# Mixture-of-experts block loop: skipping the second half of short blocks, reordered block steps, plus routing read straight from PSUM and an earlier start of the first projection

A Trainium2 kernel in raw Bass, reviewed for correctness before it was run.

## The reference

~~~python
import numpy as np
import jax
import jax.numpy as jnp
def _softmax(x, axis=-1):
    return jax.nn.softmax(x, axis=axis)
def _gelu(x):
    return jax.nn.gelu(x, approximate=True)
def _silu(x):
    return jax.nn.silu(x)
def _sigmoid(x):
    return jax.nn.sigmoid(x)
def _layernorm(x, axis=-1, eps=1e-05):
    m = jnp.mean(x, axis=axis, keepdims=True)
    v = jnp.var(x, axis=axis, keepdims=True)
    return (x - m) / jnp.sqrt(v + eps)
def _scatter_add(tgt, idx, src, axis=0):
    return tgt.at[idx].add(src)
def _segment_sum(src, seg, n):
    return jax.ops.segment_sum(src, seg, n)
kernel_name = 'mk_seq_postln_d1_jaxref_r4_2bd950'
def setup_inputs(seed: int=0):
    np.random.seed(seed)
    _w = jnp.asarray
    def _L0_attn_setup():
        import jax, jax.numpy as jnp
        import numpy as np
        import math
        B, T, C = (32, 64, 256)
        LAYER_ID, NUM_LAYERS = (12, 24)
        NEG_INF = -1e+38
        def wkv(time_decay, time_first, k, v):
            w = -jnp.exp(time_decay)
            u = time_first
            kT = jnp.swapaxes(k, 0, 1)
            vT = jnp.swapaxes(v, 0, 1)
            def step(carry, kv):
                p, q, o = carry
                kt, vt = kv
                no = jnp.maximum(o, u + kt)
                A = jnp.exp(o - no)
                Bc = jnp.exp(u + kt - no)
                y = (A * p + Bc * vt) / (A * q + Bc)
                no2 = jnp.maximum(w + o, kt)
                A2 = jnp.exp(w + o - no2)
                B2 = jnp.exp(kt - no2)
                return ((A2 * p + B2 * vt, A2 * q + B2, no2), y)
            init = (jnp.zeros((k.shape[0], k.shape[2]), k.dtype), jnp.zeros((k.shape[0], k.shape[2]), k.dtype), jnp.full((k.shape[0], k.shape[2]), NEG_INF, k.dtype))
            _, yT = jax.lax.scan(step, init, (kT, vT))
            return jnp.swapaxes(yT, 0, 1)
        key = jax.random.key(seed)
        ks = jax.random.split(key, 5)
        x = jax.random.normal(ks[0], (B, T, C), dtype=jnp.float32)
        r01 = LAYER_ID / (NUM_LAYERS - 1)
        r10 = 1.0 - LAYER_ID / NUM_LAYERS
        h = jnp.arange(C, dtype=jnp.float32)
        time_decay = -5.0 + 8.0 * (h / (C - 1)) ** (0.7 + 1.3 * r01)
        tf = (jnp.arange(C) + 1) % 3 - 1
        time_first = jnp.full((C,), math.log(0.3), jnp.float32) + 0.5 * tf.astype(jnp.float32)
        xr = (jnp.arange(C, dtype=jnp.float32) / C)[None, None, :]
        time_mix_k = xr ** r10
        time_mix_v = xr ** r10 + 0.3 * r01
        time_mix_r = xr ** (0.5 * r10)
        s = 1.0 / math.sqrt(C)
        Wk = jax.random.normal(ks[1], (C, C), jnp.float32) * s
        Wv = jax.random.normal(ks[2], (C, C), jnp.float32) * s
        Wr = jax.random.normal(ks[3], (C, C), jnp.float32) * s
        Wo = jax.random.normal(ks[4], (C, C), jnp.float32) * s
        return {'x': x, 'time_decay': time_decay, 'time_first': time_first, 'time_mix_k': time_mix_k, 'time_mix_v': time_mix_v, 'time_mix_r': time_mix_r, 'Wk': Wk, 'Wv': Wv, 'Wr': Wr, 'Wo': Wo}
    _L0_attn_in = _L0_attn_setup()
    def _L0_ffn_setup():
        import jax, jax.numpy as jnp
        import numpy as np
        D_MODEL, D_FF, N_EXPERTS, TOP_K = (256, 1024, 8, 2)
        B, S = (2, 512)
        key = jax.random.key(seed)
        ks = jax.random.split(key, 7)
        scale = 0.02
        return {'x': jax.random.normal(ks[0], (B, S, D_MODEL), dtype=jnp.float32), 'W1': jax.random.normal(ks[1], (N_EXPERTS, D_MODEL, D_FF), dtype=jnp.float32) * scale, 'b1': jnp.zeros((N_EXPERTS, D_FF), dtype=jnp.float32), 'W2': jax.random.normal(ks[2], (N_EXPERTS, D_FF, D_MODEL), dtype=jnp.float32) * scale, 'b2': jnp.zeros((N_EXPERTS, D_MODEL), dtype=jnp.float32), 'Wg': jax.random.normal(ks[3], (D_MODEL, N_EXPERTS), dtype=jnp.float32) * scale, 'bg': jnp.zeros((N_EXPERTS,), dtype=jnp.float32)}
    _L0_ffn_in = _L0_ffn_setup()
    _d = {'L0_attn_x': _L0_attn_in['x'], 'L0_attn_time_decay': _L0_attn_in['time_decay'], 'L0_attn_time_first': _L0_attn_in['time_first'], 'L0_attn_time_mix_k': _L0_attn_in['time_mix_k'], 'L0_attn_time_mix_v': _L0_attn_in['time_mix_v'], 'L0_attn_time_mix_r': _L0_attn_in['time_mix_r'], 'L0_attn_Wk': _L0_attn_in['Wk'], 'L0_attn_Wv': _L0_attn_in['Wv'], 'L0_attn_Wr': _L0_attn_in['Wr'], 'L0_attn_Wo': _L0_attn_in['Wo'], 'L0_ffn_W1': _L0_ffn_in['W1'], 'L0_ffn_b1': _L0_ffn_in['b1'], 'L0_ffn_W2': _L0_ffn_in['W2'], 'L0_ffn_b2': _L0_ffn_in['b2'], 'L0_ffn_Wg': _L0_ffn_in['Wg'], 'L0_ffn_bg': _L0_ffn_in['bg']}
    _x0 = _d['L0_attn_x']
    _d['L0_attn_x'] = jax.random.normal(jax.random.fold_in(jax.random.key(seed), 1), (2, 2048, 256), dtype=_x0.dtype)
    del _x0
    return _d
def reference(L0_attn_x, L0_attn_time_decay, L0_attn_time_first, L0_attn_time_mix_k, L0_attn_time_mix_v, L0_attn_time_mix_r, L0_attn_Wk, L0_attn_Wv, L0_attn_Wr, L0_attn_Wo, L0_ffn_W1, L0_ffn_b1, L0_ffn_W2, L0_ffn_b2, L0_ffn_Wg, L0_ffn_bg):
    def _L0_attn_ref(x, time_decay, time_first, time_mix_k, time_mix_v, time_mix_r, Wk, Wv, Wr, Wo):
        import jax, jax.numpy as jnp
        import numpy as np
        import math
        B, T, C = (32, 64, 256)
        LAYER_ID, NUM_LAYERS = (12, 24)
        NEG_INF = -1e+38
        def wkv(time_decay, time_first, k, v):
            w = -jnp.exp(time_decay)
            u = time_first
            kT = jnp.swapaxes(k, 0, 1)
            vT = jnp.swapaxes(v, 0, 1)
            def step(carry, kv):
                p, q, o = carry
                kt, vt = kv
                no = jnp.maximum(o, u + kt)
                A = jnp.exp(o - no)
                Bc = jnp.exp(u + kt - no)
                y = (A * p + Bc * vt) / (A * q + Bc)
                no2 = jnp.maximum(w + o, kt)
                A2 = jnp.exp(w + o - no2)
                B2 = jnp.exp(kt - no2)
                return ((A2 * p + B2 * vt, A2 * q + B2, no2), y)
            init = (jnp.zeros((k.shape[0], k.shape[2]), k.dtype), jnp.zeros((k.shape[0], k.shape[2]), k.dtype), jnp.full((k.shape[0], k.shape[2]), NEG_INF, k.dtype))
            _, yT = jax.lax.scan(step, init, (kT, vT))
            return jnp.swapaxes(yT, 0, 1)
        xx = jnp.pad(x, ((0, 0), (1, 0), (0, 0)))[:, :-1, :]
        xk = x * time_mix_k + xx * (1.0 - time_mix_k)
        xv = x * time_mix_v + xx * (1.0 - time_mix_v)
        xr = x * time_mix_r + xx * (1.0 - time_mix_r)
        k = jnp.einsum('btc,dc->btd', xk, Wk)
        v = jnp.einsum('btc,dc->btd', xv, Wv)
        r = jnp.einsum('btc,dc->btd', xr, Wr)
        sr = jax.nn.sigmoid(r)
        rwkv = sr * wkv(time_decay, time_first, k, v)
        return jnp.einsum('btc,dc->btd', rwkv, Wo)
    def _L0_ffn_ref(x, W1, b1, W2, b2, Wg, bg):
        import jax, jax.numpy as jnp
        import numpy as np
        D_MODEL, D_FF, N_EXPERTS, TOP_K = (256, 1024, 8, 2)
        B, S = (2, 512)
        Bx, Sx, d = x.shape
        E = W1.shape[0]
        logits = jnp.einsum('bsd,de->bse', x, Wg) + bg
        topk_scores, topk_idx = jax.lax.top_k(logits, TOP_K)
        topk_scores = jax.nn.softmax(topk_scores, axis=-1)
        tokens = x.reshape(-1, d)
        idx_flat = topk_idx.reshape(-1, TOP_K)
        sc_flat = topk_scores.reshape(-1, TOP_K)
        comb = (jax.nn.one_hot(idx_flat, E, dtype=x.dtype) * sc_flat[..., None]).sum(axis=1)
        h = jnp.einsum('td,edf->etf', tokens, W1) + b1[:, None, :]
        even = (jnp.arange(E) % 2 == 0)[:, None, None]
        a = jnp.where(even, jax.nn.gelu(h, approximate=False), jax.nn.silu(h))
        y = jnp.einsum('etf,efd->etd', a, W2) + b2[:, None, :]
        out = jnp.einsum('te,etd->td', comb, y)
        return out.reshape(Bx, Sx, d)
    x = L0_attn_x
    x = _layernorm(x + _L0_attn_ref(x, L0_attn_time_decay, L0_attn_time_first, L0_attn_time_mix_k, L0_attn_time_mix_v, L0_attn_time_mix_r, L0_attn_Wk, L0_attn_Wv, L0_attn_Wr, L0_attn_Wo), axis=-1)
    x = _layernorm(x + _L0_ffn_ref(x, L0_ffn_W1, L0_ffn_b1, L0_ffn_W2, L0_ffn_b2, L0_ffn_Wg, L0_ffn_bg), axis=-1)
    return x
_drawn_inputs = setup_inputs
def setup_inputs(seed=0):
    import zlib
    import numpy as np
    out = dict(_drawn_inputs(seed))
    spreads = {'L0_ffn_b1': (0.0, 0.325), 'L0_ffn_b2': (0.0, 0.1), 'L0_ffn_bg': (0.0, 0.1)}
    factors = {}
    for name, (base, spread) in spreads.items():
        noise = np.random.default_rng([zlib.crc32(name.encode()), seed]).standard_normal(out[name].shape)
        drawn = base * np.exp(spread * noise) if base else spread * noise
        out[name] = jnp.asarray(drawn.astype(out[name].dtype))
    for name, factor in factors.items():
        out[name] = (out[name] * factor).astype(out[name].dtype)
    return out
~~~

## The kernel before

This version passed the check below.

Parts that the change does not touch are left out, as marked.

~~~python
from contextlib import ExitStack, nullcontext
import numpy as np
import concourse.bass as bass
from concourse import mybir
ALU = mybir.AluOpType
ACT = mybir.ActivationFunctionType
AX = mybir.AxisListType
F32 = mybir.dt.float32
F32R = mybir.dt.float32r
I32 = mybir.dt.int32
U32 = mybir.dt.uint32
P = 128
class Step:
    def __init__(self, m, off, every, count, stop=0):
        self.m, self.off, self.every, self.count, self.stop = m, off, every, count, stop
    def __add__(self, k):
        return Step(self.m, self.off + k, self.every, self.count, self.stop)
    def __sub__(self, k):
        return self + -k
    @property
    def fixed(self):
        return self.m is None
# ... lines 23 to 43 left out
def build(nc, x, decay, first, mix_k, mix_v, mix_r, wkT, wvT, wrT, woT, w1, b1, w2, b2, wgT, bg, out):
    B, T, C = x.shape
    E, _, F = w1.shape
    CC = C // P
    TC = 256
    NCH = T // TC
    TH = TC // P
    J = B * TH
    N = B * TC
    W = CC * N
    TOKENS = B * T
    BLK = 256
    BH = BLK // P
    BLOCKS = (2 * TOKENS + E * (BLK - 1)) // BLK
    ALWAYS = 2 * TOKENS // BLK
    REGION = TOKENS + BLK
    DUMMY = E * REGION
    REC = C + 1
    NOWHERE = 1 << 20
    FC = F // P
    PIECES = T // P
    RING = 4
    W1E, W2E = CC * F, FC * C
    WE = W1E + W2E
    LOWEST = -1e38
    EPS = 1e-5
    xs = nc.dram_tensor("records_dram", (DUMMY + BLK, REC), F32, kind="Internal").ap()
    ys = nc.dram_tensor("expert_out_dram", (2 * TOKENS, C), F32, kind="Internal").ap()
    x1d = nc.dram_tensor("x1_dram", (B, T, C), F32, kind="Internal").ap()
    with ExitStack() as ctx:
        def sb(name, shape, dt=F32, where=ctx):
            return where.enter_context(nc.sbuf_tensor(name, shape, dt))
        def sem(name):
            return ctx.enter_context(nc.semaphore(name))
# ... lines 78 to 105 left out
        RECS = J * 2 * REC
# ... lines 107 to 110 left out
        past_s = sb("past_s", [1, BLOCKS, E])
        past_e = sb("past_e", [1, BLOCKS, E])
        tile_row = sb("tile_row", [1, BLOCKS])
        row_f = sb("row_f", [1, BLOCKS])
        ex_f = sb("ex_f", [1, BLOCKS])
        real_f = sb("real_f", [1, BLOCKS])
        row_t = sb("row_t", [1, BLOCKS], I32)
        ex_t = sb("ex_t", [1, BLOCKS], I32)
        par_t = sb("par_t", [1, BLOCKS], I32)
        var_e = sb("var_e", [P, J])
        rstd = sb("rstd", [P, 2, J])
        shift = sb("shift", [P, 2, J])
        neg_mean = sb("neg_mean", [P, J])
        stats = sb("stats", [P, J, 6])
        mv = sb("mv", [P, J, 2])
        phase_a = ExitStack()
        sb("w_slot0_place", [P, 2 * WE], F32, phase_a)
        xin = [sb(f"xin{n}", [P, B, TH, C], F32, phase_a) for n in range(2)]
        xres = [sb(f"xres{n}", [P, B, TH, C], F32, phase_a) for n in range(2)]
# ... lines 130 to 148 left out
        den = sb("den", [P, CC, B, TC], F32, phase_a)
        r0 = sb("r0", [P, CC, B, TC], F32, phase_a)
        newton = sb("newton", [P, CC, B, TC], F32, phase_a)
        mixed = newton
        wraw = [s_buf, A1, B1]
        wscaled = [num, den, r0]
        const_rows = sb("const_rows", [5 * CC, P], F32, phase_a)
        b1_rows = sb("b1_rows", [E * FC, P], F32, phase_a)
        x1T = sb("x1T", [P, CC, N], F32, phase_a)
        lg = sb("lg", [P, J, E], F32, phase_a)
        m8 = sb("m8", [P, J, 8], F32, phase_a)
        i8 = sb("i8", [P, J, 8], U32, phase_a)
        idxf = sb("idxf", [P, J, 2], F32, phase_a)
        hot = sb("hot", [P, J, 2, E], F32, phase_a)
        seen = sb("seen", [P, E], F32, phase_a)
        newly = sb("newly", [P, E], F32, phase_a)
        picks = sb("picks", [P, J, E], F32, phase_a)
        rank = sb("rank", [P, J, E], F32, phase_a)
        spread = sb("spread", [P, J, 2, E], F32, phase_a)
        slot_f = sb("slot_f", [P, J, 2], F32, phase_a)
        slot_i = [sb(f"slot_i{n}", [P, J * 2], I32, phase_a) for n in range(2)]
        def ps(name, shape, where):
            return where.enter_context(nc.psum_tensor(name, shape, F32))
# ... lines 172 to 227 left out
        x1_out = [sem(f"x1_out{n}") for n in range(2)]
        table, table_done, pads_out = sem("table"), sem("table_done"), sem("pads_out")
        bias_in, hi_done, weights_ready = sem("bias_in"), sem("hi_done"), sem("weights_ready")
        bias1_in, bias1_turned, bias1_done = sem("bias1_in"), sem("bias1_turned"), sem("bias1_done")
        rec_in = [sem(f"rec_in{n}") for n in range(RING)]
        y_out = [sem(f"y_out{n}") for n in range(RING)]
        tx_done, txh_done, txl_done = sem("tx_done"), sem("txh_done"), sem("txl_done")
        mm1_done, act_done = sem("mm1_done"), sem("act_done")
        aTh_done, aTl_done = sem("aTh_done"), sem("aTl_done")
        mm2_done, y_done = sem("mm2_done"), sem("y_done")
        exp_done, score_done = sem("exp_done"), sem("score_done")
        yy_in = [sem(f"yy_in{n}") for n in range(RING)]
        res_out = [sem(f"res_out{n}") for n in range(RING)]
        xx_in, y2_done, c_sum2 = sem("xx_in"), sem("y2_done"), sem("c_sum2")
        c_sum, c_bn, c_mv, c_var, c_rstd, c_res = (sem(n) for n in ("c_sum", "c_bn", "c_mv", "c_var", "c_rstd", "c_res"))
        BG = 16
        REC_DMAS = 2 * J * 16
        ROUTE1, ROUTE2 = 2 * J + 4, 6
        def chunks(eng, body):
            plain = lambda n: Step(None, n, 2, NCH)
            for n in range(-2, 2):
                body(plain(n))
            with eng.Fori(1, NCH // 2 - 1) as m:
                body(Step(m, 0, 2, NCH))
                body(Step(m, 1, 2, NCH))
            for n in range(NCH - 2, NCH + 2):
                body(plain(n))
        LAST = ALWAYS // RING * RING
# ... lines 256 to 264 left out
        def blocks_in_use(eng):
            return eng.value_load(ends[0:1, E - 1:E], min_val=ALWAYS, max_val=BLOCKS)
        def if_used(eng, used, u):
            return eng.If(used > u.number) if u.largest >= ALWAYS else nullcontext()
        def pieces(eng, body):
# ... lines 270 to 282 left out
        def load_chunk(sp, to, ap, i, done):
            for b in range(B):
                sp.dma_start(to[:, b], ap[b, bass.ds(i.number * TC, TC), :].rearrange("(h p) c -> p h c", p=P)).then_inc(done, 16)
        def store_chunk(sp, ap, i, rows, done):
            for b in range(B):
                sp.dma_start(ap[b, bass.ds(i.number * TC, TC), :].rearrange("(h p) c -> p h c", p=P), rows[:, b]).then_inc(done, 16)
        def phase_b_may_start(eng):
            eng.wait_ge(table_done, 1)
# ... lines 291 to 490 left out
        def _(pe):
            pe.wait_ge(made2, 7 + NCH)
            pe.wait_ge(consts_in, 5 * 16)
            pe.transpose(small_ps[:, 256:256 + 5 * CC], const_rows[:], ident[0:5 * CC, 0:5 * CC]).then_inc(consts_turned, 1)
            def turn_biases():
                pe.wait_ge(bias1_in, 16)
                pe.wait_ge(setup_dve, 1)
                pe.transpose(small_ps[:, 256:256 + E * FC], b1_rows[:], ident[0:E * FC, 0:E * FC]).then_inc(bias1_turned, 1)
            def transpose_x(c):
                pe.wait_ge(xin_in[c.slot], c.turn(16 * B, 16 * B))
                after(pe, xl_done, (c - 1).upto(CC + 1))
                if (c - 4).exists:
                    pe.wait_ge(x1T_out, (c - 4).upto(CC))
                for cc in range(CC):
                    for j in range(J):
                        ins = pe.transpose(xT_ps[:, cc, j * P:(j + 1) * P],
                                           xin[c.slot][:, j // TH, j % TH, cc * P:(cc + 1) * P], ident[:])
                    ins.then_inc(xT_done, 1)
            def project(c, mat, oc, out_ps):
                terms = [(cc, now, a, b) for cc in range(CC) for now in range(2)
# ... lines 511 to 516 left out
            def out_project(c, b):
                for h in range(TH):
                    for cc in range(CC):
                        ins = pe.matmul(wo_ps[:, h, :], mixed[:, cc, b, h * P:(h + 1) * P], wo[:, cc, :],
                                        start=cc == 0, stop=cc == CC - 1)
                ins.then_inc(wo_done, 1)
            def score_rows(c):
                if c.exists:
# ... lines 525 to 527 left out
                    for j in range(J):
                        for cc in range(CC):
                            ins = pe.matmul(lg_ps[:, j, :], x1T[:, cc, j * P:(j + 1) * P], wg[:, cc, :],
                                            start=False, stop=j == J - 1 and cc == CC - 1)
                    ins.then_inc(lg_done, 1)
            def step(i):
                for n in range(CC):
                    c = i + 1
                    if c.exists:
                        if n == 0:
                            if c.fixed and c.number == 0:
                                pe.wait_ge(w_lo, 2)
                            pe.wait_ge(xl_done, c.upto(CC + 1))
                        after(pe, gate_out, i.upto(CC, n + 1))
                        project(c, 0, n, vr_ps[n][:]).then_inc(vr_done, 1)
                    c = i - 2
                    if c.exists and n == CC - 1:
                        pe.wait_ge(x1_done, c.upto(J))
                        for cc in range(CC):
                            for j in range(J):
                                ins = pe.transpose(xT_ps[:, cc, j * P:(j + 1) * P],
                                                   rec[c.slot][:, j, 0, cc * P:(cc + 1) * P], ident[:])
                            ins.then_inc(x1T_done, 1)
                for n in range(CC):
                    c = i + 1
                    if c.exists:
                        pe.wait_ge(v_out, c.upto(CC, n + 1))
                        project(c, 1, n, vr_ps[n][:]).then_inc(vr_done, 1)
                    if n == 0:
                        if not i.fixed or i.number < NCH:
                            score_rows(i - 2)
                        if (i + 2).exists:
                            transpose_x(i + 2)
                    c = i - 1
                    if c.exists:
                        if n == 0:
# ... lines 564 to 575 left out
                if c.exists:
                    pe.wait_ge(route, c.upto(ROUTE1))
                    pe.matmul(rank_ps, before[:], picks[:], start=True, stop=False)
                    for j in range(J - 1):
# ... lines 580 to 582 left out
                    if c.fixed and c.number == NCH - 1:
                        pe.wait_ge(slots, c.upto(ROUTE2, 4))
                        pe.matmul(cnt_ps, ones[:], seen[:], start=True, stop=True).then_inc(cnt_done, 1)
                c = i + 1
                if c.exists:
                    if c.fixed and c.number == 0:
                        pe.wait_ge(w_lo, 3)
                    after(pe, d2_done, i.upto(1))
                    for oc in range(CC):
# ... lines 592 to 594 left out
            def product1(t, s):
                for b in range(FC // 2):
                    after(pe, act_done, (t - 1).upto(FC, 2 * b + 2))
                    for f in range(2):
                        terms = [(cc, part, a) for cc in range(CC) for part, a in ((0, xTh), (0, xTl), (1, xTh))]
                        for k, (cc, part, xpart) in enumerate(terms):
                            off = cc * F + (2 * b + f) * P
                            ins = pe.matmul(hT_ps[b][:, f, :], wx[:, s, part, off:off + P], xpart[t.slot % 2][:, cc, :],
                                            start=k == 0, stop=k == len(terms) - 1)
                    ins.then_inc(mm1_done, 1)
            def product2(t, s):
                for h in range(BH):
                    after(pe, y_done, (t - 1).upto(BH, h + 1))
                    terms = [(fc, a, b) for fc in range(FC) for a, b in ((aTh, 0), (aTh, 1), (aTl, 0))]
                    for k, (fc, apart, part) in enumerate(terms):
                        off = W1E + fc * C
                        ins = pe.matmul(y_ps[h], apart[t.slot % 2][:, fc, h * P:(h + 1) * P], wx[:, s, part, off:off + C],
                                        start=k == 0, stop=k == len(terms) - 1)
                    ins.then_inc(mm2_done, 1)
            used = blocks_in_use(pe)
            def block_step(t):
                u = t + 1
                if u.exists:
                    with if_used(pe, used, u):
                        expert = pe.value_load(ex_t[0:1, bass.ds(u.number, 1)], min_val=0, max_val=E - 1)
                        slot = expert % 2
                        pe.wait_ge(txl_done, u.upto(1))
                        pe.wait_ge(weights_ready, expert + 1)
                        with pe.If(slot == 0):
                            product1(u, 0)
                        with pe.Else():
                            product1(u, 1)
                u = t + 2
                if u.exists:
                    with if_used(pe, used, u):
                        pe.wait_ge(rec_in[u.slot], u.turn(16, 16))
                        after(pe, txl_done, (u - 1).upto(1))
                        for cc in range(CC):
                            for h in range(BH):
                                ins = pe.transpose(xT2_ps[:, cc, h * P:(h + 1) * P], recs[u.slot][:, h, cc * P:(cc + 1) * P], ident[:])
                        ins.then_inc(tx_done, 1)
                if t.exists:
                    with if_used(pe, used, t):
                        slot = pe.value_load(par_t[0:1, bass.ds(t.number, 1)], min_val=0, max_val=1)
                        pe.wait_ge(aTl_done, t.upto(FC // 2))
                        with pe.If(slot == 0):
                            product2(t, 0)
                        with pe.Else():
                            product2(t, 1)
            blocks(pe, block_step)
        @block.scalar
        def _(act):
            act.wait_ge(setup_dve, 1)
            act.activation(decay_c, decay_c, ACT.Exp).then_inc(setup_act, 1)
            def upper_weights(n):
                act.wait_ge(scaled[n], 2 * CC)
                act.activation(wq[:, n, :, 0, :, :], wscaled_of(n), ACT.Copy).then_inc(w_hi, 1)
            upper_weights(0)
# ... lines 653 to 657 left out
            def step(i):
# ... lines 659 to 714 left out
                if c.exists:
                    act.wait_ge(rstd_done, c.upto(1))
                    act.wait_ge(rec_out[c.slot], c.turn(REC_DMAS, BG))
                    act.wait_ge(x1_out[c.slot], c.turn(B * 16, BG))
                    for j in range(J):
                        act.activation(rec[c.slot][:, j, 0, 0:C], xres[c.slot][:, j // TH, j % TH, :], ACT.Identity,
# ... lines 721 to 730 left out
            def load_records(u):
                row = act.value_load(row_t[0:1, bass.ds(u.number, 1)], min_val=0, max_val=DUMMY)
                act.dma_start(recs[u.slot][:], xs[bass.ds(row, BLK), :].rearrange("(h p) c -> p h c", p=P)).then_inc(rec_in[u.slot], 16)
            load_records(Step(None, 0, RING, BLOCKS))
            act.wait_ge(score_done, 1)
            act.activation(score_t[:, :, 0:1], score_t[:, :, 0:1], ACT.Exp).then_inc(exp_done, 1)
            def activate(u, expert, func):
                for b in range(FC // 2 + 1):
                    if b < FC // 2:
                        act.wait_ge(mm1_done, u.upto(FC // 2, b + 1))
                        after(act, aTl_done, (u - 1).upto(FC // 2, b + 1))
                        for f in range(2):
                            act.activation(act_T[0][:, 2 * b + f, :], hT_ps[b][:, f, :], func,
                                           bias=b1_c[:, bass.ds(expert * FC + (2 * b + f), 1)]).then_inc(act_done, 1)
                    if b > 0:
                        act.wait_ge(act_done, u.upto(FC, 2 * b))
                        after(act, mm2_done, (u - 2).upto(BH))
                        act.activation(aTh[u.slot % 2][:, 2 * b - 2:2 * b, :], act_T[0][:, 2 * b - 2:2 * b, :], ACT.Copy).then_inc(aTh_done, 1)
            used = blocks_in_use(act)
            def block_step(t):
                u = t + 3
                if u.exists:
                    with if_used(act, used, u):
                        after(act, txl_done, (u - RING).upto(1))
                        load_records(u)
                u = t + 1
# ... lines 757 to 764 left out
            def second_outputs(i):
                act.wait_ge(yy_in[i.slot], i.turn(16, 16))
                after(act, c_sum2, (i - RING).upto(1))
                flat = score[:].rearrange("p n k -> p (n k)")
                for b in range(B):
                    act.activation(y2[i.slot][:, b, :], yy[i.slot][:, b, C:2 * C], ACT.Copy,
                                   scale=flat[:, bass.ds(column(i, b, 1), 1)]).then_inc(y2_done, 1)
            def out_step(i):
                second_outputs(i)
                if (i - 2).exists:
                    normalise(i - 2)
            def normalise(i):
                act.wait_ge(c_rstd, i.upto(1))
                if (i - RING).exists:
                    act.wait_ge(res_out[i.slot], i.turn(16))
                for b in range(B):
                    act.activation(res[i.slot][:, b, :], zz[i.slot][:, b, :], ACT.Identity,
                                   bias=shift_c[i.slot][:, b:b + 1], scale=rstd_c[i.slot][:, b:b + 1]).then_inc(c_res, 1)
                act.wait_ge(c_res, i.upto(B))
                act.dma_start(out[:, bass.ds(i.number * P, P), :].rearrange("b p c -> p b c"), res[i.slot][:]).then_inc(res_out[i.slot], 16)
            pieces(act, out_step)
            for n in range(PIECES - 2, PIECES):
                normalise(Step(None, n, RING, PIECES))
        @block.vector
        def _(dve):
            dve.wait_ge(consts_turned, 1)
            dve.tensor_copy(consts_c[:], small_ps[:, 256:256 + 5 * CC]).then_inc(setup_dve, 1)
            dve.wait_ge(setup_dve, 1)
            dve.tensor_scalar(unmix_c[:], mix_c, -1.0, 1.0, ALU.mult, ALU.add).then_inc(setup_dve, 1)
            dve.wait_ge(setup_dve, 2)
            scale_matrix(dve, 0)
# ... lines 796 to 799 left out
            def finish_setup():
                lower_weights(1)
                lower_weights(2)
                dve.wait_ge(setup_act, 1)
                dve.tensor_scalar(decay_c, decay_c, -1.0, None, ALU.mult).then_inc(setup_dve, 1)
                dve.wait_ge(setup_dve, 3)
                for cc in range(CC):
# ... lines 807 to 810 left out
                dve.wait_ge(bias1_turned, 1)
                dve.tensor_copy(b1_c[:], small_ps[:, 256:256 + E * FC]).then_inc(bias1_done, 1)
            def stabilise(i):
                if i.fixed and i.number == 0:
# ... lines 815 to 820 left out
                for cc in range(CC):
                    for b in range(B):
                        dve.tensor_tensor_scan(o_all[:, cc, b, 1:TC + 1], w_row[:, cc, :],
                                               k_ps[:, cc, b * TC:(b + 1) * TC], o_all[:, cc, b, 0:1],
                                               ALU.add, ALU.max).then_inc(o_done, 1)
                dve.wait_ge(o_done, i.upto(CC * B))
                after(dve, relu_done, (i - 1).upto(2))
                for cc in range(CC):
                    dve.scalar_tensor_tensor(out=s_buf[:, cc], in0=k_ps[:, cc, :].rearrange("p (b t) -> p b t", b=B),
                                             scalar=first_c[:, cc:cc + 1], in1=o_all[:, cc, :, 0:TC],
                                             op0=ALU.add, op1=ALU.subtract).then_inc(s_done, 1)
                dve.tensor_tensor(A2[:], o_all[:, :, :, 0:TC], o_all[:, :, :, 1:TC + 1], ALU.subtract).then_inc(d3_done, 1)
                after(dve, b2v_done, (i - 1).upto(1))
                dve.tensor_tensor(B2[:], k_ps[:].rearrange("p c (b t) -> p c b t", b=B), o_all[:, :, :, 1:TC + 1],
                                  ALU.subtract).then_inc(d2_done, 1)
            def divide(c):
                dve.wait_ge(r0_done, c.upto(1))
                after(dve, wo_done, (c - 1).upto(2))
                dve.tensor_tensor(newton[:], den[:], r0[:], ALU.mult).then_inc(div_done, 1)
                dve.wait_ge(div_done, c.upto(3, 1))
                dve.scalar_tensor_tensor(out=newton[:], in0=newton[:], scalar=2.0, in1=r0[:],
                                         op0=ALU.subtract, op1=ALU.mult).then_inc(div_done, 1)
                dve.wait_ge(div_done, c.upto(3, 2))
                dve.wait_ge(num_done, c.upto(2))
                dve.tensor_tensor(newton[:], num[:], newton[:], ALU.mult).then_inc(div_done, 1)
                dve.wait_ge(div_done, c.upto(3))
                dve.wait_ge(gate_out, c.upto(CC))
                dve.scalar_tensor_tensor(out=mixed[:], in0=newton[:], scalar=-1.0, in1=gate[c.slot][:],
                                         op0=ALU.mult, op1=ALU.mult).then_inc(mixed_done, 1)
            def choose(c):
                dve.wait_ge(lg_done, c.upto(1))
                dve.tensor_copy(lg[:], lg_ps).then_inc(route, 1)
                dve.wait_ge(route, c.upto(ROUTE1, 1))
                take_wait(dve)
                for j in range(J):
                    dve.max(m8[:, j, :], lg[:, j, :]).then_inc(route, 1)
                dve.wait_ge(route, c.upto(ROUTE1, 1 + J))
                take_wait(dve)
                for j in range(J):
                    dve.max_index(i8[:, j, :], m8[:, j, :], lg[:, j, :]).then_inc(route, 1)
                dve.tensor_copy(top2[:].rearrange("p i j k -> p (i j k)")[:, bass.ds(c.number * (2 * J), 2 * J)].rearrange(
                    "p (j k) -> p j k", j=J), m8[:, :, 0:2]).then_inc(top2_done, 1)
                dve.wait_ge(route, c.upto(ROUTE1, 1 + 2 * J))
                dve.tensor_copy(idxf[:], i8[:, :, 0:2]).then_inc(route, 1)
                dve.wait_ge(route, c.upto(ROUTE1, 2 + 2 * J))
                dve.tensor_tensor(hot[:], expert_no[:].unsqueeze(1).unsqueeze(1).broadcast_to([P, J, 2, E]),
                                  idxf[:].unsqueeze(3).broadcast_to([P, J, 2, E]), ALU.is_equal).then_inc(route, 1)
                dve.wait_ge(route, c.upto(ROUTE1, 3 + 2 * J))
                dve.tensor_tensor(picks[:], hot[:, :, 0, :], hot[:, :, 1, :], ALU.add).then_inc(route, 1)
            def accumulate(i):
                dve.wait_ge(a2_done, i.upto(CC))
                dve.wait_ge(b2_done, i.upto(1))
                if i.fixed and i.number == 0:
                    dve.memset(q_all[:, :, :, 0:1], 0.0).then_inc(qp_carry, 1)
                    dve.memset(p_all[:, :, :, 0:1], 0.0).then_inc(qp_carry, 1)
                else:
                    dve.wait_ge(aq_done, (i - 1).upto(1))
# ... lines 878 to 880 left out
                for all_, add, done in ((q_all, B2, q_done), (p_all, b2v, p_done)):
                    if all_ is p_all:
                        dve.wait_ge(b2v_done, i.upto(1))
                    for cc in range(CC):
                        for b in range(B):
                            dve.tensor_tensor_scan(all_[:, cc, b, 1:TC + 1], A2[:, cc, b, :], add[:, cc, b, :],
                                                   all_[:, cc, b, 0:1], ALU.mult, ALU.add).then_inc(done, 1)
            def lower_halves(c):
                dve.wait_ge(xh_done, c.upto(CC + 1))
# ... lines 890 to 894 left out
                for cc in range(CC):
                    dve.tensor_tensor(xl[c.slot][:, cc, :, 1:TC + 1], xT_ps[:, cc, :].rearrange("p (b t) -> p b t", b=B),
                                      xh[c.slot][:, cc, :, 1:TC + 1].bitcast(F32), ALU.subtract).then_inc(xl_done, 1)
            def numerator(i):
                dve.wait_ge(a1_done, i.upto(1))
                dve.wait_ge(p_done, i.upto(CC * B))
                dve.tensor_tensor(num[:], A1[:], p_all[:, :, :, 0:TC], ALU.mult).then_inc(num_done, 1)
                dve.wait_ge(num_done, i.upto(2, 1))
                dve.wait_ge(bv_done, i.upto(1))
# ... lines 904 to 912 left out
            def place(c):
                dve.wait_ge(rank_done, c.upto(1))
                dve.tensor_tensor(rank[:], rank_ps, region_no[:].unsqueeze(1).broadcast_to([P, J, E]), ALU.add).then_inc(slots, 1)
                dve.tensor_reduce(newly[:], picks[:].rearrange("p j e -> p e j"), AX.X, ALU.add).then_inc(slots, 1)
                dve.wait_ge(slots, c.upto(ROUTE2, 2))
                dve.tensor_tensor(spread[:], hot[:], rank[:].unsqueeze(2).broadcast_to([P, J, 2, E]), ALU.mult).then_inc(slots, 1)
                dve.wait_ge(slots, c.upto(ROUTE2, 3))
                dve.tensor_tensor(seen[:], seen[:], newly[:], ALU.add).then_inc(slots, 1)
                dve.wait_ge(slots, c.upto(ROUTE2, 4))
                dve.tensor_reduce(slot_f[:], spread[:], AX.X, ALU.add).then_inc(slots, 1)
                dve.wait_ge(slots, c.upto(ROUTE2, 5))
                dve.tensor_copy(slot_i[c.slot][:].rearrange("p (j k) -> p j k", j=J), slot_f[:]).then_inc(slots, 1)
            def label(c):
                dve.wait_ge(rec_out[c.slot], c.turn(REC_DMAS, BG))
                dve.tensor_copy(rec[c.slot][:, :, :, C:REC].bitcast(I32),
                                dest_all[:, bass.ds(c.number * (2 * J), 2 * J)].rearrange("p (j k a) -> p j k a", j=J, a=1)
# ... lines 929 to 933 left out
            def add_residual(c, b):
                dve.wait_ge(wo_done, c.upto(2, b + 1))
                if b == 0:
                    dve.wait_ge(xres_in[c.slot], c.turn(16 * B, 16 * B))
                dve.tensor_tensor(xres[c.slot][:, b], wo_ps[:], xres[c.slot][:, b], ALU.add).then_inc(res_done, 1)
            def step(i):
# ... lines 940 to 952 left out
            step_no = [0]
            def link(ins):
                step_no[0] += 1
                ins.then_inc(table, 1)
                dve.wait_ge(table, step_no[0])
            dve.wait_ge(made, 4)
            dve.wait_ge(cnt_done, 1)
            link(dve.tensor_copy(cnt_f[:], cnt_ps[0:1, :]))
            link(dve.tensor_tensor(pad_row[:], cnt_f[:], region_no[0:1, :], ALU.add))
            link(dve.tensor_scalar(cnt_i[:], cnt_f[:], 1.0, float(BLK - 1), ALU.max, ALU.add))
            link(dve.tensor_scalar(tiles_i[:], cnt_i[:], BLK.bit_length() - 1, None, ALU.logical_shift_right))
            link(dve.tensor_copy(tiles_f[:], tiles_i[:]))
            link(dve.tensor_tensor_scan(ends_f[:], ones[0:1, 0:E], tiles_f[:], 0.0, ALU.mult, ALU.add))
            link(dve.tensor_tensor(starts_f[:], ends_f[:], tiles_f[:], ALU.subtract))
            link(dve.tensor_copy(ends[:], ends_f[:]))
            link(dve.scalar_tensor_tensor(out=rowbase[:], in0=starts_f[:], scalar=-float(BLK), in1=region_no[0:1, :],
                                          op0=ALU.mult, op1=ALU.add))
            over = lambda a: a[:].unsqueeze(1).broadcast_to([1, BLOCKS, E])
            link(dve.tensor_tensor(past_s[:], tile_f[:], over(starts_f), ALU.is_ge))
            link(dve.tensor_tensor(past_e[:], tile_f[:], over(ends_f), ALU.is_ge))
            link(dve.tensor_tensor(past_s[:], past_s[:], past_e[:], ALU.subtract))
            link(dve.tensor_tensor(past_s[:], past_s[:], over(rowbase), ALU.mult))
            link(dve.tensor_reduce(row_f[:], past_s[:], AX.X, ALU.add))
            link(dve.tensor_reduce(ex_f[:], past_e[:], AX.X, ALU.add))
            link(dve.tensor_scalar(real_f[:], ex_f[:], float(E), None, ALU.is_lt))
            link(dve.tensor_tensor(real_f[:], real_f[:], tile_row[:], ALU.mult))
            link(dve.scalar_tensor_tensor(out=row_t[:], in0=row_f[:], scalar=float(DUMMY), in1=real_f[:],
                                          op0=ALU.add, op1=ALU.add))
            link(dve.tensor_scalar(ex_t[:], ex_f[:], float(E - 1), None, ALU.min))
            link(dve.tensor_scalar(par_t[:], ex_t[:], 1, None, ALU.bitwise_and))
            dve.tensor_tensor(score_t[:, :, 0:1], top2[:].rearrange("p i j k -> p (i j) k")[:, :, 1:2],
                              top2[:].rearrange("p i j k -> p (i j) k")[:, :, 0:1], ALU.subtract).then_inc(score_done, 1)
            dve.tensor_copy(cnt_f[:], cnt_f[:]).then_inc(table_done, 1)
            phase_b_may_start(dve)
            used = blocks_in_use(dve)
            def block_step(t):
                u = t - 1
                if u.exists:
                    with if_used(dve, used, u):
                        expert = dve.value_load(ex_t[0:1, bass.ds(u.number, 1)], min_val=0, max_val=E - 1)
                        if u.fixed and u.number == 0:
                            dve.wait_ge(bias_in, 16)
                        after(dve, y_out[u.slot], u.turn(16 * BH))
                        for h in range(BH):
                            dve.wait_ge(mm2_done, u.upto(BH, h + 1))
                            dve.tensor_tensor(y_sb[u.slot][:, h, :], y_ps[h], b2_b[:, bass.ds(expert * C, C)],
                                              ALU.add).then_inc(y_done, 1)
                u = t + 1
                if u.exists:
                    with if_used(dve, used, u):
                        after(dve, mm2_done, (u - 2).upto(BH))
                        for b in range(FC // 2):
                            dve.wait_ge(aTh_done, u.upto(FC // 2, b + 1))
                            dve.tensor_tensor(aTl[u.slot % 2][:, 2 * b:2 * b + 2, :], act_T[0][:, 2 * b:2 * b + 2, :],
                                              aTh[u.slot % 2][:, 2 * b:2 * b + 2, :].bitcast(F32),
                                              ALU.subtract).then_inc(aTl_done, 1)
                u = t + 2
                if u.exists:
                    with if_used(dve, used, u):
                        dve.wait_ge(tx_done, u.upto(1))
                        after(dve, mm1_done, (u - 2).upto(FC // 2))
                        dve.tensor_copy(xTh[u.slot % 2][:], xT2_ps[:]).then_inc(txh_done, 1)
                        after(dve, y_out[u.slot], u.turn(16 * BH))
                        dve.tensor_copy(dest[u.slot][:], recs[u.slot][:, :, C:REC].rearrange("p h a -> p (h a)").bitcast(I32)).then_inc(table, 1)
                        dve.wait_ge(txh_done, u.upto(1))
                        dve.tensor_tensor(xTl[u.slot % 2][:], xT2_ps[:], xTh[u.slot % 2][:].bitcast(F32),
                                          ALU.subtract).then_inc(txl_done, 1)
            dve.wait_ge(exp_done, 1)
            link(dve.tensor_scalar(score[:, :, 1:2], score_t[:, :, 0:1], 1.0, None, ALU.add))
            link(dve.reciprocal(score[:, :, 0:1], score[:, :, 1:2]))
            link(dve.tensor_tensor(score[:, :, 1:2], score_t[:, :, 0:1], score[:, :, 0:1], ALU.mult))
            blocks(dve, block_step)
            dve.wait_ge(xx_in, 16 * B)
            flat = score[:].rearrange("p n k -> p (n k)")
            def first_sum(i):
                dve.wait_ge(yy_in[i.slot], i.turn(16, 16))
                after(dve, c_res, (i - RING).upto(B))
                for b in range(B):
                    dve.scalar_tensor_tensor(
                        out=zz[i.slot][:, b, :], in0=yy[i.slot][:, b, 0:C], scalar=flat[:, bass.ds(column(i, b, 0), 1)],
                        in1=xx[:, bass.ds(i.number, 1), b, :].rearrange("p a c -> p (a c)"),
                        op0=ALU.mult, op1=ALU.add).then_inc(c_sum, 1)
            def second_sum(i):
                dve.wait_ge(c_sum, i.upto(B))
# ... lines 1037 to 1058 left out
INPUTS = ["L0_attn_x", "L0_attn_time_decay", "L0_attn_time_first", "L0_attn_time_mix_k", "L0_attn_time_mix_v",
          "L0_attn_time_mix_r", "L0_attn_Wk", "L0_attn_Wv", "L0_attn_Wr", "L0_attn_Wo", "L0_ffn_W1", "L0_ffn_b1",
          "L0_ffn_W2", "L0_ffn_b2", "L0_ffn_Wg", "L0_ffn_bg"]
TRANSPOSED = {"L0_attn_Wk", "L0_attn_Wv", "L0_attn_Wr", "L0_attn_Wo"}
def kernel(**inputs):
# ... lines 1064 to 1067 left out
    for name in INPUTS:
# ... lines 1069 to 1071 left out
        aps.append(nc.dram_tensor(f"in_{name}", a.shape, mybir.dt.from_np(a.dtype), kind="ExternalInput").ap())
    shape = arrays["in_L0_attn_x"].shape
    aps.append(nc.dram_tensor("out", shape, F32, kind="ExternalOutput").ap())
# ... lines 1075 to 1077 left out
~~~

## The change

The change removes work and waiting from both phases. A new table `full_t` tells TensorE which 256-row blocks hold more than 128 real records, so the second half of `product2` can be skipped for the others, with `mm2_done` split per half. The block steps on TensorE and VectorE prepare block t+2 before finishing t+1. In phase A, `choose` takes top-8 and indices directly from `lg_ps`, and the first projection waits for one prepared weight matrix instead of two.

~~~diff
--- before.py
+++ after.py
@@ -116,8 +116,11 @@
         real_f = sb("real_f", [1, BLOCKS])
         row_t = sb("row_t", [1, BLOCKS], I32)
         ex_t = sb("ex_t", [1, BLOCKS], I32)
         par_t = sb("par_t", [1, BLOCKS], I32)
+        rest_f = sb("rest_f", [1, BLOCKS])
+        restbase = sb("restbase", [1, E])
+        full_t = sb("full_t", [1, BLOCKS], I32)
         var_e = sb("var_e", [P, J])
         rstd = sb("rstd", [P, 2, J])
         shift = sb("shift", [P, 2, J])
         neg_mean = sb("neg_mean", [P, J])
@@ -154,9 +157,8 @@
         wscaled = [num, den, r0]
         const_rows = sb("const_rows", [5 * CC, P], F32, phase_a)
         b1_rows = sb("b1_rows", [E * FC, P], F32, phase_a)
         x1T = sb("x1T", [P, CC, N], F32, phase_a)
-        lg = sb("lg", [P, J, E], F32, phase_a)
         m8 = sb("m8", [P, J, 8], F32, phase_a)
         i8 = sb("i8", [P, J, 8], U32, phase_a)
         idxf = sb("idxf", [P, J, 2], F32, phase_a)
         hot = sb("hot", [P, J, 2, E], F32, phase_a)
@@ -233,17 +235,17 @@
         y_out = [sem(f"y_out{n}") for n in range(RING)]
         tx_done, txh_done, txl_done = sem("tx_done"), sem("txh_done"), sem("txl_done")
         mm1_done, act_done = sem("mm1_done"), sem("act_done")
         aTh_done, aTl_done = sem("aTh_done"), sem("aTl_done")
-        mm2_done, y_done = sem("mm2_done"), sem("y_done")
+        mm2_done, y_done = [sem(f"mm2_done{n}") for n in range(BH)], sem("y_done")
         exp_done, score_done = sem("exp_done"), sem("score_done")
         yy_in = [sem(f"yy_in{n}") for n in range(RING)]
         res_out = [sem(f"res_out{n}") for n in range(RING)]
         xx_in, y2_done, c_sum2 = sem("xx_in"), sem("y2_done"), sem("c_sum2")
         c_sum, c_bn, c_mv, c_var, c_rstd, c_res = (sem(n) for n in ("c_sum", "c_bn", "c_mv", "c_var", "c_rstd", "c_res"))
         BG = 16
         REC_DMAS = 2 * J * 16
-        ROUTE1, ROUTE2 = 2 * J + 4, 6
+        ROUTE1, ROUTE2 = 2 * J + 3, 6
         def chunks(eng, body):
             plain = lambda n: Step(None, n, 2, NCH)
             for n in range(-2, 2):
                 body(plain(n))
@@ -535,9 +537,9 @@
                     c = i + 1
                     if c.exists:
                         if n == 0:
                             if c.fixed and c.number == 0:
-                                pe.wait_ge(w_lo, 2)
+                                pe.wait_ge(w_lo, 1)
                             pe.wait_ge(xl_done, c.upto(CC + 1))
                         after(pe, gate_out, i.upto(CC, n + 1))
                         project(c, 0, n, vr_ps[n][:]).then_inc(vr_done, 1)
                     c = i - 2
@@ -550,8 +552,10 @@
                             ins.then_inc(x1T_done, 1)
                 for n in range(CC):
                     c = i + 1
                     if c.exists:
+                        if c.fixed and c.number == 0:
+                            pe.wait_ge(w_lo, 2)
                         pe.wait_ge(v_out, c.upto(CC, n + 1))
                         project(c, 1, n, vr_ps[n][:]).then_inc(vr_done, 1)
                     if n == 0:
                         if not i.fixed or i.number < NCH:
@@ -601,19 +605,26 @@
                             off = cc * F + (2 * b + f) * P
                             ins = pe.matmul(hT_ps[b][:, f, :], wx[:, s, part, off:off + P], xpart[t.slot % 2][:, cc, :],
                                             start=k == 0, stop=k == len(terms) - 1)
                     ins.then_inc(mm1_done, 1)
-            def product2(t, s):
-                for h in range(BH):
-                    after(pe, y_done, (t - 1).upto(BH, h + 1))
-                    terms = [(fc, a, b) for fc in range(FC) for a, b in ((aTh, 0), (aTh, 1), (aTl, 0))]
-                    for k, (fc, apart, part) in enumerate(terms):
-                        off = W1E + fc * C
-                        ins = pe.matmul(y_ps[h], apart[t.slot % 2][:, fc, h * P:(h + 1) * P], wx[:, s, part, off:off + C],
-                                        start=k == 0, stop=k == len(terms) - 1)
-                    ins.then_inc(mm2_done, 1)
+            def product2(t, s, h):
+                terms = [(fc, a, b) for fc in range(FC) for a, b in ((aTh, 0), (aTh, 1), (aTl, 0))]
+                for k, (fc, apart, part) in enumerate(terms):
+                    off = W1E + fc * C
+                    ins = pe.matmul(y_ps[h], apart[t.slot % 2][:, fc, h * P:(h + 1) * P], wx[:, s, part, off:off + C],
+                                    start=k == 0, stop=k == len(terms) - 1)
+                ins.then_inc(mm2_done[h], 1)
             used = blocks_in_use(pe)
             def block_step(t):
+                u = t + 2
+                if u.exists:
+                    with if_used(pe, used, u):
+                        pe.wait_ge(rec_in[u.slot], u.turn(16, 16))
+                        after(pe, txl_done, (u - 1).upto(1))
+                        for cc in range(CC):
+                            for h in range(BH):
+                                ins = pe.transpose(xT2_ps[:, cc, h * P:(h + 1) * P], recs[u.slot][:, h, cc * P:(cc + 1) * P], ident[:])
+                        ins.then_inc(tx_done, 1)
                 u = t + 1
                 if u.exists:
                     with if_used(pe, used, u):
                         expert = pe.value_load(ex_t[0:1, bass.ds(u.number, 1)], min_val=0, max_val=E - 1)
@@ -623,25 +634,31 @@
                         with pe.If(slot == 0):
                             product1(u, 0)
                         with pe.Else():
                             product1(u, 1)
-                u = t + 2
-                if u.exists:
-                    with if_used(pe, used, u):
-                        pe.wait_ge(rec_in[u.slot], u.turn(16, 16))
-                        after(pe, txl_done, (u - 1).upto(1))
-                        for cc in range(CC):
-                            for h in range(BH):
-                                ins = pe.transpose(xT2_ps[:, cc, h * P:(h + 1) * P], recs[u.slot][:, h, cc * P:(cc + 1) * P], ident[:])
-                        ins.then_inc(tx_done, 1)
                 if t.exists:
                     with if_used(pe, used, t):
                         slot = pe.value_load(par_t[0:1, bass.ds(t.number, 1)], min_val=0, max_val=1)
                         pe.wait_ge(aTl_done, t.upto(FC // 2))
+                        after(pe, y_done, (t - 1).upto(BH))
                         with pe.If(slot == 0):
-                            product2(t, 0)
+                            product2(t, 0, 0)
                         with pe.Else():
-                            product2(t, 1)
+                            product2(t, 1, 0)
+                        if t.fixed and t.number == 0:
+                            with pe.If(slot == 0):
+                                product2(t, 0, 1)
+                            with pe.Else():
+                                product2(t, 1, 1)
+                        else:
+                            full = pe.value_load(full_t[0:1, bass.ds(t.number, 1)], min_val=0, max_val=1)
+                            with pe.If(full == 0):
+                                pe.sem_inc(mm2_done[1], 1)
+                            with pe.Else():
+                                with pe.If(slot == 0):
+                                    product2(t, 0, 1)
+                                with pe.Else():
+                                    product2(t, 1, 1)
             blocks(pe, block_step)
         @block.scalar
         def _(act):
             act.wait_ge(setup_dve, 1)
@@ -743,9 +760,10 @@
                             act.activation(act_T[0][:, 2 * b + f, :], hT_ps[b][:, f, :], func,
                                            bias=b1_c[:, bass.ds(expert * FC + (2 * b + f), 1)]).then_inc(act_done, 1)
                     if b > 0:
                         act.wait_ge(act_done, u.upto(FC, 2 * b))
-                        after(act, mm2_done, (u - 2).upto(BH))
+                        for h in range(BH):
+                            after(act, mm2_done[h], (u - 2).upto(1))
                         act.activation(aTh[u.slot % 2][:, 2 * b - 2:2 * b, :], act_T[0][:, 2 * b - 2:2 * b, :], ACT.Copy).then_inc(aTh_done, 1)
             used = blocks_in_use(act)
             def block_step(t):
                 u = t + 3
@@ -848,25 +866,23 @@
                 dve.scalar_tensor_tensor(out=mixed[:], in0=newton[:], scalar=-1.0, in1=gate[c.slot][:],
                                          op0=ALU.mult, op1=ALU.mult).then_inc(mixed_done, 1)
             def choose(c):
                 dve.wait_ge(lg_done, c.upto(1))
-                dve.tensor_copy(lg[:], lg_ps).then_inc(route, 1)
-                dve.wait_ge(route, c.upto(ROUTE1, 1))
                 take_wait(dve)
                 for j in range(J):
-                    dve.max(m8[:, j, :], lg[:, j, :]).then_inc(route, 1)
-                dve.wait_ge(route, c.upto(ROUTE1, 1 + J))
+                    dve.max(m8[:, j, :], lg_ps[:, j, :]).then_inc(route, 1)
+                dve.wait_ge(route, c.upto(ROUTE1, J))
                 take_wait(dve)
                 for j in range(J):
-                    dve.max_index(i8[:, j, :], m8[:, j, :], lg[:, j, :]).then_inc(route, 1)
+                    dve.max_index(i8[:, j, :], m8[:, j, :], lg_ps[:, j, :]).then_inc(route, 1)
                 dve.tensor_copy(top2[:].rearrange("p i j k -> p (i j k)")[:, bass.ds(c.number * (2 * J), 2 * J)].rearrange(
                     "p (j k) -> p j k", j=J), m8[:, :, 0:2]).then_inc(top2_done, 1)
+                dve.wait_ge(route, c.upto(ROUTE1, 2 * J))
+                dve.tensor_copy(idxf[:], i8[:, :, 0:2]).then_inc(route, 1)
                 dve.wait_ge(route, c.upto(ROUTE1, 1 + 2 * J))
-                dve.tensor_copy(idxf[:], i8[:, :, 0:2]).then_inc(route, 1)
-                dve.wait_ge(route, c.upto(ROUTE1, 2 + 2 * J))
                 dve.tensor_tensor(hot[:], expert_no[:].unsqueeze(1).unsqueeze(1).broadcast_to([P, J, 2, E]),
                                   idxf[:].unsqueeze(3).broadcast_to([P, J, 2, E]), ALU.is_equal).then_inc(route, 1)
-                dve.wait_ge(route, c.upto(ROUTE1, 3 + 2 * J))
+                dve.wait_ge(route, c.upto(ROUTE1, 2 + 2 * J))
                 dve.tensor_tensor(picks[:], hot[:, :, 0, :], hot[:, :, 1, :], ALU.add).then_inc(route, 1)
             def accumulate(i):
                 dve.wait_ge(a2_done, i.upto(CC))
                 dve.wait_ge(b2_done, i.upto(1))
@@ -966,15 +982,21 @@
             link(dve.tensor_tensor(starts_f[:], ends_f[:], tiles_f[:], ALU.subtract))
             link(dve.tensor_copy(ends[:], ends_f[:]))
             link(dve.scalar_tensor_tensor(out=rowbase[:], in0=starts_f[:], scalar=-float(BLK), in1=region_no[0:1, :],
                                           op0=ALU.mult, op1=ALU.add))
+            link(dve.scalar_tensor_tensor(out=restbase[:], in0=starts_f[:], scalar=float(BLK), in1=cnt_f[:],
+                                          op0=ALU.mult, op1=ALU.add))
             over = lambda a: a[:].unsqueeze(1).broadcast_to([1, BLOCKS, E])
             link(dve.tensor_tensor(past_s[:], tile_f[:], over(starts_f), ALU.is_ge))
             link(dve.tensor_tensor(past_e[:], tile_f[:], over(ends_f), ALU.is_ge))
             link(dve.tensor_tensor(past_s[:], past_s[:], past_e[:], ALU.subtract))
+            link(dve.tensor_reduce(ex_f[:], past_e[:], AX.X, ALU.add))
+            link(dve.tensor_tensor(past_e[:], past_s[:], over(restbase), ALU.mult))
             link(dve.tensor_tensor(past_s[:], past_s[:], over(rowbase), ALU.mult))
             link(dve.tensor_reduce(row_f[:], past_s[:], AX.X, ALU.add))
-            link(dve.tensor_reduce(ex_f[:], past_e[:], AX.X, ALU.add))
+            link(dve.tensor_reduce(rest_f[:], past_e[:], AX.X, ALU.add))
+            link(dve.tensor_tensor(rest_f[:], rest_f[:], tile_row[:], ALU.subtract))
+            link(dve.tensor_scalar(full_t[:], rest_f[:], float(P + DUMMY), None, ALU.is_gt))
             link(dve.tensor_scalar(real_f[:], ex_f[:], float(E), None, ALU.is_lt))
             link(dve.tensor_tensor(real_f[:], real_f[:], tile_row[:], ALU.mult))
             link(dve.scalar_tensor_tensor(out=row_t[:], in0=row_f[:], scalar=float(DUMMY), in1=real_f[:],
                                           op0=ALU.add, op1=ALU.add))
@@ -993,20 +1015,11 @@
                         if u.fixed and u.number == 0:
                             dve.wait_ge(bias_in, 16)
                         after(dve, y_out[u.slot], u.turn(16 * BH))
                         for h in range(BH):
-                            dve.wait_ge(mm2_done, u.upto(BH, h + 1))
+                            dve.wait_ge(mm2_done[h], u.upto(1))
                             dve.tensor_tensor(y_sb[u.slot][:, h, :], y_ps[h], b2_b[:, bass.ds(expert * C, C)],
                                               ALU.add).then_inc(y_done, 1)
-                u = t + 1
-                if u.exists:
-                    with if_used(dve, used, u):
-                        after(dve, mm2_done, (u - 2).upto(BH))
-                        for b in range(FC // 2):
-                            dve.wait_ge(aTh_done, u.upto(FC // 2, b + 1))
-                            dve.tensor_tensor(aTl[u.slot % 2][:, 2 * b:2 * b + 2, :], act_T[0][:, 2 * b:2 * b + 2, :],
-                                              aTh[u.slot % 2][:, 2 * b:2 * b + 2, :].bitcast(F32),
-                                              ALU.subtract).then_inc(aTl_done, 1)
                 u = t + 2
                 if u.exists:
                     with if_used(dve, used, u):
                         dve.wait_ge(tx_done, u.upto(1))
@@ -1016,8 +1029,18 @@
                         dve.tensor_copy(dest[u.slot][:], recs[u.slot][:, :, C:REC].rearrange("p h a -> p (h a)").bitcast(I32)).then_inc(table, 1)
                         dve.wait_ge(txh_done, u.upto(1))
                         dve.tensor_tensor(xTl[u.slot % 2][:], xT2_ps[:], xTh[u.slot % 2][:].bitcast(F32),
                                           ALU.subtract).then_inc(txl_done, 1)
+                u = t + 1
+                if u.exists:
+                    with if_used(dve, used, u):
+                        for h in range(BH):
+                            after(dve, mm2_done[h], (u - 2).upto(1))
+                        for b in range(FC // 2):
+                            dve.wait_ge(aTh_done, u.upto(FC // 2, b + 1))
+                            dve.tensor_tensor(aTl[u.slot % 2][:, 2 * b:2 * b + 2, :], act_T[0][:, 2 * b:2 * b + 2, :],
+                                              aTh[u.slot % 2][:, 2 * b:2 * b + 2, :].bitcast(F32),
+                                              ALU.subtract).then_inc(aTl_done, 1)
             dve.wait_ge(exp_done, 1)
             link(dve.tensor_scalar(score[:, :, 1:2], score_t[:, :, 0:1], 1.0, None, ALU.add))
             link(dve.reciprocal(score[:, :, 0:1], score[:, :, 1:2]))
             link(dve.tensor_tensor(score[:, :, 1:2], score_t[:, :, 0:1], score[:, :, 0:1], ALU.mult))
~~~

## The check

The check is the build for the chip, then a run in the instruction-level simulator with its race detector on. The run must end, and the outputs must be finite and agree with the reference within bounds. The ways it can end:

A. it passes
B. a data race: two accesses to the same memory (SBUF, PSUM or DRAM) that nothing orders, a PSUM bank conflict among them
C. a semaphore race: a wait that different increments can meet, or an increment or clear that is not ordered with a wait and can change what the wait sees
D. deadlock or hang: instructions wait on each other for ever, whether the build finds the cycle, the simulator stops, or the run times out
E. NaN or inf turns up in an output or on the way
F. wrong values: finite, but they differ from the reference by more than the check allows
G. a read of memory that was never written or still holds another tile's data, or an access out of bounds
H. the build refuses the kernel: no space, an operand or instruction that the hardware rules do not allow, or a check of the builder such as low-precision accumulation
I. the chip stops the program with an error

## The review, before the run

**Skipped half and `mm2_done[1]` (riskiest).** `pe.sem_inc(mm2_done[1], 1)` is a sequencer increment, which the Trainium skill's PSUM page says is no completion signal for earlier matmuls.
- Half 0 has its own semaphore, raised by its last matmul, so nobody takes the `sem_inc` as proof that half 0 finished. ScalarE (`aTh`) and VectorE (`aTl`) wait on both semaphores.
- `after(pe, y_done, (t - 1).upto(BH))` stands before both halves. `y_done` reaches 2t only after VectorE has waited for `mm2_done[1]` >= t. Every earlier increment has therefore landed before the `sem_inc` of block t.
- Each used block adds exactly one to each semaphore on either branch, matching `u.upto(1)` and `(u - 2).upto(1)`.

**Stale `y_ps[1]`.** When `full == 0`, VectorE still reads `y_ps[1]`. Block 0 always computes half 1, so the bytes are written and finite. The last writer was ordered by an earlier wait, and the next writer waits for `y_done`. The affected rows are pad records; their results should be dropped through the `NOWHERE` destination, as before.

**`full_t` arithmetic.** From `row_t = row_f + DUMMY + real_f` and `rowbase = region - 256*starts`, `tile_row` must be 256t - DUMMY.
- `rest_f` is then 256*starts + cnt - 256t + DUMMY, and the test `> P + DUMMY` means more than 128 records remain.
- A remainder of 128 gives 0 and 129 gives 1. Half 0 is the first 128 rows under `"(h p) c -> p h c"`.
- Values stay below 45,000, exact in fp32.
- `ex_f` is reduced before `past_e` is overwritten, `past_s` is still the one-hot when multiplied by `restbase`, and every step goes through `link`.
- The first nine links keep their numbers.

**Reordered block steps.** TensorE step t is now transpose(t+2), product1(t+1), product2(t). VectorE is y(t-1), split(t+2), aTl(t+1).
- transpose(t+2) needs `txl_done` of t+1, from VectorE step t-1, and `rec_in` of t+2, issued in ScalarE step t-1.
- split(t+2) needs that transpose and `mm1_done` of t, from TensorE step t-1.
- aTl(t+1) needs `aTh_done` of t+1, hence product1(t+1), which has no wait of its own on VectorE step t.
- product2(t) needs aTl(t) from VectorE step t-1 and y(t-1), first in VectorE step t.
- No cycle. `xTh`/`xTl` reuse remains guarded by `mm1_done` of u-2, and `xT2_ps` by `txl_done`.

**Routing from `lg_ps`.** `route` gets 4 + 4 + 3 = 11 increments per chunk, and `ROUTE1 = 2 * J + 3` is 11. The waits at 4, 8, 9 and 10 follow the matching producers.
- `lg_ps` is now held until `max_index` ends. TensorE waits for the full `route` count of chunk c before the rank matmul. Since that step must reach `NCH - 1` by i = NCH + 1, its chunk is i - 2, so the wait precedes `score_rows(c + 1)`.
- The same chain orders `m8` and `i8` reuse, because `lg_done` of c+1 follows it.
- The rank write cannot meet the `max` reads in one bank.
- Each instruction has one PSUM tensor input and 8 columns, which is legal.

**Weights.** `w_lo` >= 1 before mat 0, 2 before mat 1 and 3 before mat 2 fits the visible order, with `lower_weights(1)` and `(2)` in `finish_setup`. Only the first projection and its copy move earlier, and VectorE's path to `w_lo` = 2 never depended on mat 1.

**Space and build.** The persistent tables add about 350 bytes per partition and `lg` returns 128. One more semaphore is used. All visible uses of `mm2_done` are indexed.

**Least trust.** The `sem_inc` branch deserves the least trust, together with any elided user of `mm2_done` or of a fixed `table` count. A weight loader that waits on `y_done` would be unaffected.

Chances: A 79%, B 5%, C 4%, D 3%, E 1%, F 2%, G 1%, H 4%, I 1%.

Forecast: A

## The result

The version passed the check.

## Why

**Skipped second half.** `pe.sem_inc(mm2_done[1], 1)` does not by itself prove that any matmul has finished.

- It is safe because `after(pe, y_done, (t - 1).upto(BH))` stands before both halves of block t. `y_done` reaches 2t only after VectorE has passed `dve.wait_ge(mm2_done[h], u.upto(1))` for both halves of block t-1. By then every earlier increment of `mm2_done[1]` has landed.
- Each used block adds one to each semaphore on either branch, so `u.upto(1)` and `(u - 2).upto(1)` count correctly.
- Half 0 has its own semaphore. With one shared counter, the sequencer increment could stand in for half 0's still-running matmuls.
- With a wait on only the first half, as in the older `upto(BH, h + 1)` at h = 0, the `sem_inc` could satisfy VectorE's wait for block t-1 while that block's half 1 was still in flight.
- Without the `sem_inc`, VectorE would wait for ever on `mm2_done[1]` at the first block that skips its second half.

**Stale `y_ps[1]`.** VectorE still reads this half for a short block. The test `if t.fixed and t.number == 0` makes block 0 compute it always, so the bytes have been written. If block 0 could skip, a short first block would make VectorE read a half that no `product2` had written.

**The table.**

- `row_t` needs region + 256(t - starts), so `tile_row` must be 256t - `DUMMY`. That value is inferred, because the line that fills `tile_row` is left out.
- `rest_f` is then `DUMMY` plus the records left from this block on, and `float(P + DUMMY)` asks whether more than 128 remain.
- With `DUMMY` = 34816 and at most 4096 records for an expert, `rest_f` in a used block is at most 38912, exact in fp32.
- Order matters twice. `ex_f` is reduced before `past_e` is overwritten, and `past_s` is multiplied by `restbase` before `rowbase` is multiplied into it in place. Either slip would give wrong experts or wrong flags. `link` makes each step wait for the last.

**Reordered steps.**

- On TensorE, `product2` of block t needs `aTl_done` of t from VectorE step t-1, and `y_done` of t-1 from the first part of VectorE step t.
- From TensorE, that first part needs nothing later than step t-1.
- The split of t+2 follows it and needs the transpose that TensorE now does first. Among these waits no cycle closes.

**Routing from PSUM.** The reads of `lg_ps` now last until `max_index` ends. `route` receives 4 + 4 + 3 = 11 per chunk, which is `2 * J + 3`. TensorE waits for all 11 before the rank matmul, and the next `score_rows` comes later in its order. Leaving `ROUTE1` at 12 would have made that first wait unreachable.

**Weights.** The wait of 1 covers matrix 0. The new `pe.wait_ge(w_lo, 2)` precedes the first use of matrix 1. Dropping it could have left matrix 1's lower half unordered against its first readers; the producer of `v_out`, the other wait there, is in lines left out.

**Not settled.** The pass does not show how many blocks took the skip branch; that depends on the drawn routing. The lines that place `lg_ps` in a bank, write pad destinations and scatter `y_sb` are left out, so their part rests on the pass. No run with a part removed is shown, and the broken variants above are not run.

## On a chip

The Trainium skill's page "PSUM — Partial Sum Buffer" says that a sequencer increment can fire while earlier matmuls are still running; the code meets this with the `y_done` wait, but no chip run is shown. The same page says two engines that access one bank and quadrant at the same time raise an error, and the longer `max` and `max_index` reads of `lg_ps` are tested against that only in the simulator. Whether the added branches save time on a chip is also not shown.

## The review in hindsight

The forecast was right. The deciding step was to ask what the bare `sem_inc` could be mistaken for, and to close it with `y_done`: the count 2t is reachable only after VectorE has waited for `mm2_done[1]` >= t. That handles the most dangerous line by counting, without trusting that TensorE's program order implies completion.

Two other steps carried weight. The review derived `tile_row` from the `row_t` formula and so checked the threshold at 128 and 129. It also fixed the chunk of the rank matmul as i - 2, which makes the `route` wait come before the next write of `lg_ps`.

One point was left open. "The rank write cannot meet the `max` reads in one bank" holds, but it speaks of the rank write alone. The transposes and projections that TensorE issues between `score_rows` and that wait were not discussed. Their banks are set in lines left out, so the review could have listed this as open.

## What to carry to other kernels

When a branch replaces engine work by a bare semaphore increment, check that every earlier increment of that semaphore has been consumed before it, and that no reader takes it as completion of other work. Give each part that may be skipped its own semaphore, count one increment per trip on both branches, and check that the buffer that is still read was written before, that this write is ordered before the read, and that its stale values reach no result. When a copy out of PSUM is removed, check the longer reads against every access of that bank by another engine, and correct every count that included the copy.
